# A change to a kernel

A Trainium2 kernel in raw Bass. Each change is traced through the code before it is run; then its result is given, and at the end why.

## The inputs

From the reference program:

~~~python
kernel_name = 'mk_flamingo_gated_d1_seqx_r4_baa6c3'
~~~

The reference program's inputs, by name, type and shape:

~~~text
x: float32 [64, 128, 256]
ctx_1024: float32 [64, 128, 256]
mask_BxS2_bf0: bool [64, 128]
g_xattn: float32 [1]
g_ffn: float32 [1]
L0_xattn_Wq: float32 [256, 1024]
L0_xattn_Wk: float32 [256, 1024]
L0_xattn_Wv: float32 [256, 1024]
L0_xattn_Wo: float32 [1024, 256]
L0_xattn_bo: float32 [256]
L0_ffn_w_gate: float32 [768, 256]
L0_ffn_w_up: float32 [768, 256]
L0_ffn_w_down: float32 [256, 768]
~~~

## The kernel

This version passes the check below. Parts that the changes do not touch are left out, as marked.

~~~python
from contextlib import ExitStack
import concourse.bass as bass
from concourse import mybir
ALU = mybir.AluOpType
ACT = mybir.ActivationFunctionType
F32 = mybir.dt.float32
F32R = mybir.dt.float32r
I16 = mybir.dt.int16
U16 = mybir.dt.uint16
U8 = mybir.dt.uint8
X = mybir.AxisListType.X
P = 128
NB = 4
HD = 64
# ... lines 15 to 24 left out
def wait(eng, s, n):
    if not isinstance(n, int) or n > 0:
        eng.wait_ge(s, n)
class Handover:
    def __init__(self, nc, st, G, D, KC, IC):
        def sb(name, shape, dt=F32):
            return st.enter_context(nc.sbuf_tensor(name, shape, dt, side="right"))
        def sem(name):
            return st.enter_context(nc.semaphore(name))
# ... lines 34 to 37 left out
        self.banks = [st.enter_context(nc.psum_tensor(n, [P, NB * P], F32)) for n in ("trans", "pv")]
# ... lines 39 to 42 left out
def attention(nc, x, ctx, mask, g_xattn, wq, wk, wv, wo, bo, w_ffn, ident, ones, x1_d, xn2_d, w_raw, amax_x, wd, hand):
    B, S, D = x.shape
    INNER = wq.shape[1]
    assert S == P and D == 2 * P and INNER % P == 0 and B % NB == 0
    KC = D // P
    NC = INNER // P
    G = B // NB
    U = G * NC
    T = NB * P
    VH = 512
# ... lines 53 to 80 stand in the diff
        def sem(name):
            return st.enter_context(nc.semaphore(name))
        w_hi = [sb(f"w{n}_hi", [P, KC * INNER], F32R) for n in "qkvo"]
# ... lines 84 to 92 left out
        v_sb = sb("v_sb", [P, NB, INNER])
        masked = sb("masked", [P, 2, NB, P])
        prob = sb("prob", [P, 2, 2, NB, P])
        probT = sb("probT", [P, 2, NB, P])
        neg_max = sb("neg_max", [P, 2, NB])
        psums = sb("psums", [P, 2, NB])
        rsums = sb("rsums", [P, 2, NB])
# ... lines 100 to 104 left out
        x1, xn2, x1_stored, xn2_stored = hand.x1, hand.xn2, hand.x1_stored, hand.xn2_stored
# ... lines 106 to 113 left out
        m_sum, m_dif, v_sum, m_sq, v_eps = (sb(n, [P, NB]) for n in ("m_sum", "m_dif", "v_sum", "m_sq", "v_eps"))
        rstd = sb("rstd", [P, NB])
        rstd2 = sb("rstd2", [P, NB])
# ... lines 117 to 122 stand in the diff
        w_loaded = [sem(f"w_loaded{i}") for i in range(len(PIECES))]
        w_high = sem("w_high")
        w_ready = sem("w_ready")
# ... lines 126 to 139 left out
        projected = [sem(f"projected{b}") for b in range(2)]
        copied = [sem(f"copied{b}") for b in range(2)]
        high_done = sem("high_done")
        scored = sem("scored")
        masked_done = sem("masked_done")
        max_done = sem("max_done")
        exp_done = sem("exp_done")
# ... lines 147 to 153 stand in the diff
        x1_ready = sem("x1_ready")
        wo_done = sem("wo_done")
        stats2_done = sem("stats2_done")
# ... lines 157 to 164 left out
        ffn_copied = sem("ffn_copied")
# ... lines 166 to 173 left out
        def wait_x1(eng, g):
            if isinstance(g, int) and g == 0:
                return
            eng.wait_ge(x1_ready, 2 * g)
        def drive(eng, step):
            for c in range(NC):
                step(0, c)
            with eng.Fori(1, G - 1) as i:
                for c in range(NC):
                    step(i, c)
            for c in range(NC):
# ... lines 185 to 195 stand in the diff
        def parts(g, c):
            u = g * NC + c
            if not isinstance(g, int):
                return u, True, True, True, True
            return u, u < U, 0 < u <= U, 2 <= u < U + 2, g < G - 1
        def w_stage(n):
            if n == 2:
                return v_sb[:, 2:2 + KC, :]
            a = w_raw[:, (n % 2) * KC * INNER:(n % 2 + 1) * KC * INNER] if n < 2 else w_raw[:, 0:KC * INNER]
            return a.rearrange("p (k n) -> p k n", k=KC if n < 2 else 1)
# ... lines 206 to 211 stand in the diff
        block = st.enter_context(nc.Block())
        @block.sync
        def _(sp):
# ... lines 215 to 218 left out
            def load_mask(g):
                rows = mask[bass.ds(g * NB, NB)].rearrange("(o b) k -> o b k", o=1)
                sp.dma_start(mask_u8[:], rows.broadcast_to([P, NB, P])).then_inc(mask_loaded, 16)
            def load_w(i):
                n, lo, hi = PIECES[i]
                if n < 3:
                    src = (wq, wk, wv)[n].rearrange("(c p) n -> p c n", p=P)[:, :, lo:hi]
                    to = staged(i)
                else:
                    src = wo.rearrange("(c p) n -> p c n", p=P)
                    to = w_raw[:, 0:KC * INNER].rearrange("p (c n) -> p c n", n=wo.shape[1])
                sp.dma_start(to, src).then_inc(w_loaded[i], 16)
# ... lines 231 to 241 left out
            sp.wait_ge(w_ready, 4)
# ... lines 243 to 248 left out
            def load_next(g):
                sp.wait_ge(mask_ready, g + 1)
                sp.wait_ge(projected[1], nth(g, 1)[1])
# ... lines 252 to 256 left out
            sp.wait_ge(w_ready, len(PIECES))
# ... lines 258 to 265 left out
            for b in range(2):
                sp.wait_ge(xn2_stored, 16 * (b + 1))
                sp.dma_start(hand.xin[:, b], xn2_d[:, b]).then_inc(hand.x_loaded[b], 16)
            store(G - 1)
        @block.gpsimd
        def _(gp):
            gp.memset(ident[:], 0.0).then_inc(ident_zero, 1)
# ... lines 273 to 278 left out
            for low in range(2):
                rows = slice(low * HALF, (low + 1) * HALF)
# ... lines 281 to 293 left out
            def step(g, c):
                u, new, soft, old, more = parts(g, c)
                if soft:
                    for h in range(2):
                        gp.wait_ge(recip_done, 2 * (u - 1) + h + 1)
                        pr = prob[:, (c + 1) % 2, h]
                        gp.tensor_tensor(pr, pr, rsums[:, h, :].rearrange("p (b o) -> p b o", o=1).broadcast_to([P, NB, P]),
                                         ALU.mult).then_inc(normed, 1)
# ... lines 302 to 306 left out
                if c == YC + 1 and new and not (isinstance(g, int) and g == 0):
                    make_rstd2(g - 1)
                if c == 5 and new and more:
# ... lines 310 to 315 left out
            for h in range(2):
                gp.wait_ge(recip_done, 2 * (U - 1) + h + 1)
                pr = prob[:, (NC - 1) % 2, h]
                gp.tensor_tensor(pr, pr, rsums[:, h, :].rearrange("p (b o) -> p b o", o=1).broadcast_to([P, NB, P]),
                                 ALU.mult).then_inc(normed, 1)
            make_rstd2(G - 1)
        @block.scalar
        def _(act):
            def w_high_part(i):
                act.wait_ge(w_loaded[i], 16)
                nc.scalar.activation(w_part(w_hi, i), staged(i), ACT.Copy).then_inc(w_high, 1)
            def high(g, i, n):
                b, before = nth(g, i)
# ... lines 329 to 347 stand in the diff
                    act.wait_ge(projected[b], before + 1)
                    wait(act, scored, 2 * u)
                    nc.scalar.activation(qT[:], proj[b][:], ACT.Copy, scale=SCALE).then_inc(copied[b], 1)
                nxt = c == NC - 1 and new and more
                ts = jobs_of(c, "t")
                if nxt:
                    for i, n in ts[:KC]:
# ... lines 355 to 360 stand in the diff
                    act.wait_ge(projected[b], before + 1)
                    wait(act, scored, 2 * u)
# ... lines 363 to 371 stand in the diff
                    wait(act, wo_done, u - 2)
                    nc.scalar.activation(o_hi[:], pv[:], ACT.Copy).then_inc(out_high, 1)
                if isinstance(g, int) and g == 0 and c < 3:
# ... lines 375 to 379 left out
            w_high_part(2)
            w_high_part(3)
# ... lines 382 to 407 stand in the diff
            def w_low_part(i):
                dve.wait_ge(w_high, i + 1)
                nc.vector.tensor_tensor(w_part(w_lo, i), staged(i), w_part(w_hi, i).bitcast(F32), ALU.subtract).then_inc(w_ready, 1)
# ... lines 411 to 435 left out
            def low(g, i, n, high_before):
                b, before = nth(g, i)
                dve.wait_ge(high_done, high_before + 1)
                nc.vector.tensor_tensor(t_lo[n // KC][:, n % KC, :], proj[b][:], t_hi[n // KC][:, n % KC, :].bitcast(F32),
                                        ALU.subtract).then_inc(copied[b], 1)
            def step(g, c):
                u, new, soft, old, more = parts(g, c)
                nxt = c == NC - 1 and new and more
                if soft:
                    for h in range(2):
                        n = 2 * (u - 1) + h + 1
                        dve.wait_ge(scored, n)
                        wait(dve, exp_done, NB * (n - 2))
                        nc.vector.tensor_tensor(masked[:, h], score[h][:], mask_add[:], ALU.add).then_inc(masked_done, 1)
                        dve.wait_ge(masked_done, n)
                        nc.vector.tensor_reduce(neg_max[:, h, :], masked[:, h], X, ALU.max, negate=True).then_inc(max_done, 1)
                        if nxt:
                            low(g, *jobs_of(c, "t")[h], 2 * KC * (g + 1) + h)
                if c == 0 and new:
                    dve.wait_ge(mask_loaded, 16 * (g + 1))
                    if isinstance(g, int) and g == 0:
                        dve.wait_ge(consts, 4)
                    for e in range(2):
                        last = nc.vector.scalar_tensor_tensor(mask_add[:, e::2], mask_u8[:, e::2], -FMAX,
                                                              causal[:, e:e + 1].broadcast_to([P, NB // 2, P]),
# ... lines 461 to 470 stand in the diff
                    nc.vector.reciprocal(rsums[:, 0, :], psums[:, 0, :]).then_inc(recip_done, 1)
                if new:
                    for i, n in jobs_of(c, "v"):
                        b, before = nth(g, i)
# ... lines 475 to 480 stand in the diff
                    layernorm_moments(g + 1)
                if c == 6 and new and more:
# ... lines 483 to 492 stand in the diff
                    dve.wait_ge(out_high, u - 1)
                    wait(dve, wo_done, u - 2)
                    nc.vector.tensor_tensor(o_lo[:], hand.banks[1][:], o_hi[:].bitcast(F32), ALU.subtract).then_inc(out_split, 1)
                if isinstance(g, int):
                    for work, n in beside.get((g, c), []):
                        work(n)
                if c == YC and new and not (isinstance(g, int) and g == 0):
                    second_stats(g - 1)
                if c == 4 and new and more:
                    layernorm_stats(g + 1)
                if c == YC + 3 and new and not (isinstance(g, int) and g == 0):
                    second_norm(g - 1)
                if c == NC - 1 and new and more and not (isinstance(g, int) and g == 0):
# ... lines 506 to 511 left out
            def weight_scales(n):
# ... lines 513 to 518 left out
                nc.vector.reciprocal(w_inv[:], w_scale[:]).then_inc(dequantised, 1)
# ... lines 520 to 535 left out
            def residual(g):
                dve.wait_ge(xres_ready, g)
                wait(dve, x1_stored, 16 * (g - 1))
                dve.wait_ge(wo_done, NC * g)
                for n in range(2):
                    rows = slice(n * NB // 2, (n + 1) * NB // 2)
                    nc.vector.scalar_tensor_tensor(x1[:, rows], y[:, rows], tg[:, 0:1],
                                                   xres[:, rows], ALU.mult, ALU.add).then_inc(x1_ready, 1)
# ... lines 544 to 560 left out
            for h in range(2):
                nc.vector.memset(score[h][:], 0.0).then_inc(score_zero, 1)
            w_low_part(0)
            normalise(0)
            w_low_part(1)
            for n in range(2 * KC):
                low(-1, first_job(n), n, n)
# ... lines 568 to 577 stand in the diff
                nc.vector.reciprocal(rsums[:, h, :], psums[:, h, :]).then_inc(recip_done, 1)
            def ffn_low_part(n):
                dve.wait_ge(ffn_high, n + 1)
                to, bank = ffn_weights(n, 1)
                nc.vector.tensor_tensor(to, bank, ffn_weights(n, 0)[0].bitcast(F32), ALU.subtract).then_inc(ffn_copied, 1)
            for h in range(2):
                n = 2 * (U - 1) + h + 1
                dve.wait_ge(scored, n)
                dve.wait_ge(exp_done, NB * (n - 2))
# ... lines 587 to 601 stand in the diff
            dve.wait_ge(xres_ready, G)
            dve.wait_ge(x1_stored, 16 * (G - 1))
            for n in range(2):
                rows = slice(n * NB // 2, (n + 1) * NB // 2)
                dve.wait_ge(half_out, n + 1)
                nc.vector.scalar_tensor_tensor(x1[:, rows], y[:, rows], tg[:, 0:1],
                                               xres[:, rows], ALU.mult, ALU.add).then_inc(x1_ready, 1)
            second_stats(G - 1)
            second_max(G - 2).then_inc(max_taken, 1)
# ... lines 611 to 617 stand in the diff
            pe.wait_ge(consts, 1)
            def product(b, before, stat, mov, n=KC):
                wait(pe, copied[b], before)
                passes = [(k, s, m) for k in range(n) for s, m in split(0, 1)]
                for j, (k, s, m) in enumerate(passes):
                    last = nc.tensor.matmul(proj[b][:], stat(s, k), mov(m, k), start=(j == 0), stop=(j == len(passes) - 1))
                last.then_inc(projected[b], 1)
            def weights_left(g, c, i, n):
                b, before = nth(g, i)
                w, t = (w_hi[n], w_lo[n]), (t_hi[n], t_lo[n])
                product(b, before, lambda s, k: w[s][:, k * INNER + c * P:k * INNER + (c + 1) * P], lambda m, k: t[m][:, k, :])
            def value(g, i, n):
                b, before = nth(g, i)
                e, half = n % NB, n // NB
                t, w = (t_hi[1], t_lo[1]), (w_hi[2], w_lo[2])
                product(b, before, lambda s, k: t[s][:, k, e * P:(e + 1) * P],
                        lambda m, k: w[m][:, k * INNER + half * VH:k * INNER + (half + 1) * VH])
            def transpose_in(g, i, n):
                b, before = nth(g, i)
                if n == 0:
                    pe.wait_ge(xn_ready, g + 2)
                if n == KC:
                    pe.wait_ge(ctx_loaded, 16 * (g + 2))
                wait(pe, copied[b], before)
                src = (xn, ctx_in)[n // KC]
# ... lines 643 to 654 stand in the diff
                    b, before = nth(g, i)
# ... lines 656 to 664 stand in the diff
                        scores_free(*then)
                    for h in range(2):
                        last = nc.tensor.matmul(pv[h * HD:(h + 1) * HD, b, :], v_sb[:, b, c * P + h * HD:c * P + (h + 1) * HD],
                                                probT[:, h, b, :], start=True, stop=True)
                last.then_inc(pv_done, 1)
            def scores(g, c, u):
                rows = [slice(h * HD, (h + 1) * HD) for h in range(2)]
                if isinstance(u, int) and u == 0:
                    pe.wait_ge(score_zero, 2)
                for b in range(NB):
                    late = 1 - b % 2
                    for half in (late, 1 - late):
                        keys = P if half == late else HALF
                        at = b * P + half * HALF
                        for h in range(2):
                            last = nc.tensor.matmul(score[h][half * HALF:(half + 1) * HALF, b, 0:keys], qT[rows[h], at:at + HALF],
                                                    kT[rows[h], b * P:b * P + keys], start=True, stop=True)
                            if b == NB - 1 and half != late:
                                last.then_inc(scored, 1)
            def out_product(u, c, o=(o_hi, o_lo), end=False):
                pe.wait_ge(out_split, u + 1)
                w = (w_hi[3], w_lo[3])
                for e in range(NB):
                    if end and e == NB // 2:
                        last.then_inc(half_out, 1)
                    for j, (s, m) in enumerate(split(0, 1)):
                        last = nc.tensor.matmul(y[:, e, :], o[s][:, e * P:(e + 1) * P], w[m][:, c * D:(c + 1) * D],
                                                start=(c == 0 and j == 0 and e % 2 == 0), stop=(c == NC - 1 and j == 2), skip_group_check=True)
                last.then_inc(half_out if end else wo_done, 1)
            def step(g, c):
                u, new, soft, old, more = parts(g, c)
                co = (c - 2) % NC
                nxt = c == NC - 1 and new and more
# ... lines 698 to 714 stand in the diff
                        wait_x1(pe, g)
# ... lines 716 to 740 stand in the diff
                    scores(g, c, u)
            for n in range(11 * NB):
                nc.tensor.transpose(trans[:, n % NB, :], ident[:], ident[:])
            for n in range(2 * KC):
                transpose_in(-1, first_job(n), n)
# ... lines 746 to 756 stand in the diff
                        at = W1 + (h * HI + e) * D + k * P
                    else:
# ... lines 759 to 786 stand in the diff
    with eng.Fori(1, G // 2 - 1) as i:
        step(2 * i, 0, False)
        step(2 * i + 1, 1, False)
    step(G - 2, 0, False)
    step(G - 1, 1, True)
def product(nc, bank, stat, mov, KC):
    passes = [(k, s, m) for k in range(KC) for s, m in split(0, 1)]
    for j, (k, s, m) in enumerate(passes):
        last = nc.tensor.matmul(bank, stat(s, k), mov(m, k), start=(j == 0), stop=(j == len(passes) - 1))
    return last
def gate_products(nc, w_raw, ident, ones, xn2_d, n_x_d, gate_d, wup, n_x, xT, stage, amax_x, ext_gate, s_x, G, hand):
    I, KC = wup[0].shape[2], wup[0].shape[1]
    D = KC * P
    IC, T = I // P, NB * P
    RING = IC
    W1 = IC * D
    with ExitStack() as st:
        def sb(name, shape, dt=F32):
            return st.enter_context(nc.sbuf_tensor(name, shape, dt))
        def sem(name):
            return st.enter_context(nc.semaphore(name))
        wgate, xin, x_loaded, x_transposed = hand.wgate, hand.xin, hand.x_loaded, hand.x_transposed
# ... lines 809 to 839 left out
        def _(sp):
# ... lines 841 to 853 left out
            sp.wait_ge(hand.x1_stored, 16 * G)
            sp.wait_ge(hand.xn2_stored, 16 * G)
# ... lines 856 to 864 left out
        def _(act):
            for n in range(len(w_jobs)):
                act.wait_ge(w_transposed, n + 1)
                to, bank = weights(n, 0)
                nc.scalar.activation(to, bank, ACT.Copy).then_inc(w_high, 1)
            def quantise_x(t):
                wait(act, x_split, 2 * t)
                for k in range(KC):
                    act.wait_ge(x_transposed, KC * t + k + 1)
                    nc.scalar.activation(n_full[:, k, :], tr[k][:], ACT.Copy, scale=inv_x[:, 0:1]).then_inc(x_int, 1)
            def widen_x(t, b, part):
                wait(act, product_done, IC * (t - 1))
                act.wait_ge(x_split, 2 * t + part + 1)
                nc.scalar.activation(xT[b][part][:], n_x[:, b, part], ACT.Copy).then_inc(x_ready, 1)
            def step(t, b, last):
                if not last:
                    quantise_x(t + 1)
                for n in range(IC):
# ... lines 883 to 886 left out
                    nc.scalar.activation(stage[b][:, n * T:(n + 1) * T], ring[n][:], ACT.Copy).then_inc(staged, 1)
# ... lines 888 to 891 left out
            for k in range(KC):
                for part in range(2):
# ... lines 894 to 897 left out
                    nc.scalar.activation(xT[0][part][:, k, :], n_x[:, 0, part, k, :], ACT.Copy).then_inc(first_ready if k < KC - 1 else x_ready, 1)
            two_buffers(act, G, step)
        @block.vector
        def _(dve):
# ... lines 902 to 908 left out
            v.reciprocal(inv_x[:], s_x[:]).then_inc(scale_step, 1)
            dve.wait_ge(scale_step, 2)
            def low_part(n):
                dve.wait_ge(w_high, n + 1)
                to, bank = weights(n, 1)
                v.tensor_tensor(to, bank, weights(n, 0)[0].bitcast(F32), ALU.subtract).then_inc(w_copied, 1)
# ... lines 915 to 939 left out
        def _(pe):
            for n, (k, h) in enumerate(w_jobs):
                if n == 0:
                    pe.wait_ge(amax_local, 1)
                    nc.tensor.transpose(ring[0][0:1, 0:P], a1[:], ident[:]).then_inc(amax_row, 1)
# ... lines 945 to 958 left out
            def step(t, b, last):
                first = isinstance(t, int) and t == 0
# ... lines 961 to 989 left out
def gate_scales(nc, ident, ones, gate_d, last_gate, ext_gate, s_x, s_g, k_g, k_p, s_p, G, N):
    with ExitStack() as st:
        def sb(name, shape, dt=F32):
            return st.enter_context(nc.sbuf_tensor(name, shape, dt))
        def sem(name):
            return st.enter_context(nc.semaphore(name))
# ... lines 996 to 999 left out
        rows = st.enter_context(nc.psum_tensor("rows_g", [P, P], F32))
# ... lines 1001 to 1019 left out
        with ExitStack() as st1:
            block = st1.enter_context(nc.Block())
            @block.tensor
            def _(pe):
                pe.wait_ge(local, 2)
                nc.tensor.transpose(rows[0:2, :], a1[:], ident[:]).then_inc(row_done, 1)
# ... lines 1026 to 1028 left out
            def _(act):
# ... lines 1030 to 1032 left out
            def _(dve):
# ... lines 1034 to 1042 left out
                v.tensor_reduce(tops[:], rows[0:2, :], X, ALU.max).then_inc(top_done, 1)
                dve.wait_ge(top_done, 1)
                v.tensor_scalar(spread[:], ident[0:2, 0:2], tops[:, 0:1], None, ALU.mult).then_inc(spread_done, 1)
# ... lines 1046 to 1059 left out
        with ExitStack() as st2:
# ... lines 1061 to 1068 left out
            loaded, rounded, sig_done, sig_int, prod_done, reduced, am_local, am_row, am_topped, am_all = (
                st2.enter_context(nc.semaphore(n)) for n in
# ... lines 1071 to 1075 left out
            def _(sp):
# ... lines 1077 to 1084 left out
            def _(pe):
                pe.wait_ge(slow_known, 1)
                with if_slow(pe):
                    pe.wait_ge(am_local, 1)
                    nc.tensor.transpose(rows[0:1, :], am1[:], ident[:]).then_inc(am_row, 1)
# ... lines 1090 to 1092 left out
            def _(act):
                act.wait_ge(slow_known, 1)
                with if_slow(act):
                    with act.Fori(0, G) as t:
                        act.wait_ge(loaded, 16 * t + 16)
                        nc.scalar.activation(n_g[:], gate[:], ACT.Copy, scale=k_g[:, 0:1]).then_inc(rounded, 1)
# ... lines 1099 to 1101 left out
            def _(dve):
                v = nc.vector
                dve.wait_ge(slow_known, 1)
                with if_slow(dve):
# ... lines 1106 to 1116 left out
                    v.tensor_reduce(am_top[:], rows[0:1, :], X, ALU.max).then_inc(am_topped, 1)
# ... lines 1118 to 1132 left out
    KC, T = wup[0].shape[1], NB * P
    for e in range(2):
        n = 2 * i + e
        last = product(nc, pair[:, e * T:(e + 1) * T], lambda s, k: wup[s][:, k, n * P:(n + 1) * P],
                       lambda m, k: xT[m][:, k, :], KC)
# ... lines 1138 to 1150 left out
def up_products(nc, n_x_d, gate_d, up_d, wup, n_x, xT, gate, sig, n_s, stage, n_p, ahead, amax_up, s_g, k_g, k_p, G, IC):
    T = NB * P
    KC = wup[0].shape[1]
# ... lines 1154 to 1156 left out
    with ExitStack() as st:
        def sb(name, shape, dt=F32):
            return st.enter_context(nc.sbuf_tensor(name, shape, dt))
        def sem(name):
            return st.enter_context(nc.semaphore(name))
# ... lines 1162 to 1183 left out
        def before(t, r, q):
# ... lines 1185 to 1188 left out
        def _(sp):
# ... lines 1190 to 1214 left out
        def _(act):
            def round_gate(t, h):
                wait(act, gate_loaded[h], 16 * t)
                wait(act, silu_int[h], t)
                nc.scalar.activation(n_g[:, h], gate[:, h], ACT.Copy, scale=k_g[:, 0:1]).then_inc(rounded[h], 1)
# ... lines 1220 to 1227 left out
            def keep(t, r, q, i):
# ... lines 1229 to 1233 left out
                to = stage[1 if isinstance(t, int) and t == G - 1 else 0]
                nc.scalar.activation(to[:, i * PN:(i + 1) * PN], pair[((r * PAIRS + i) % RING)][:], ACT.Copy).then_inc(staged, 1)
            def step(t, r, q):
                first = isinstance(t, int) and t == 0
# ... lines 1238 to 1251 left out
        def _(dve):
# ... lines 1253 to 1273 left out
        def _(gp):
# ... lines 1275 to 1286 left out
        def _(pe):
# ... lines 1288 to 1301 left out
def hidden_max(nc, ident, ones, n_x_d, n_u_d, up_d, wup, n_x, xT, up, n_u, hid, n_p, ahead, prefetch, amax_up, amax_hid, s_x, s_p, s_hid, G, N):
    KC, T = wup[0].shape[1], NB * P
# ... lines 1304 to 1314 left out
    def step_of(p):
        kind, n = order[p]
# ... lines 1317 to 1322 left out
    with ExitStack() as st:
        def sb(name, shape, dt=F32):
            return st.enter_context(nc.sbuf_tensor(name, shape, dt))
        def sem(name):
            return st.enter_context(nc.semaphore(name))
# ... lines 1328 to 1348 left out
        def _(sp):
# ... lines 1350 to 1367 left out
        def _(act):
# ... lines 1369 to 1390 left out
        def _(gp):
# ... lines 1392 to 1397 left out
        def _(dve):
# ... lines 1399 to 1439 left out
        def _(pe):
# ... lines 1441 to 1464 left out
def down_products(nc, loads, g_ffn, ident, ones, n_h, n_low, res, n_p, wd, out, amax_hid, s_hid, G, IC):
    D = wd[0].shape[1] // IC
    KC, T = D // P, NB * P
# ... lines 1468 to 1470 left out
    with ExitStack() as st:
        def sb(name, shape, dt=F32):
            return st.enter_context(nc.sbuf_tensor(name, shape, dt))
        def sem(name):
            return st.enter_context(nc.semaphore(name))
# ... lines 1476 to 1507 left out
        def _(sp):
# ... lines 1509 to 1531 left out
        def _(act):
# ... lines 1533 to 1555 left out
        def _(dve):
# ... lines 1557 to 1578 left out
            def result(t, b):
# ... lines 1580 to 1582 left out
                for h in range(2):
                    rows = slice(h * NB // 2, (h + 1) * NB // 2)
# ... lines 1585 to 1616 left out
        def _(pe):
# ... lines 1618 to 1646 left out
def program(nc, x, ctx, mask, g_xattn, g_ffn, wq, wk, wv, wo, bo, w_gate, w_up, w_down, out):
    B, S, D = x.shape
    I = w_up.shape[0]
    G, IC, KC, T = B // NB, I // P, D // P, NB * P
# ... lines 1651 to 1653 left out
        return nc.dram_tensor(name, shape, dt, kind="Internal").ap()
# ... lines 1655 to 1660 left out
    with ExitStack() as st:
        def sb(name, shape, dt=F32):
            return st.enter_context(nc.sbuf_tensor(name, shape, dt))
# ... lines 1664 to 1668 left out
        ident = sb("ident", [P, P])
# ... lines 1670 to 1673 left out
        hand = Handover(nc, before_n_p, G, D, KC, IC)
# ... lines 1675 to 1677 left out
        with ExitStack() as st1:
            def sb1(name, shape, dt=F32, side="left"):
                return st1.enter_context(nc.sbuf_tensor(name, shape, dt, side=side))
# ... lines 1681 to 1729 left out
~~~

## The check

Each version is built for the chip and then run in the instruction-level simulator with its race detector on. The run must end, and the outputs must be finite and agree with the reference within bounds. A version can fail by a data race, a semaphore race, a deadlock, NaN or inf, wrong values, a read of memory that it has not written, or a refusal by the build. The simulator fills memory that was never written with NaN and refuses most reads of bytes that still belong to an earlier tile.

## Change 1, to the kernel above

~~~diff
--- before.py
+++ after.py
@@ -53,28 +53,35 @@
     HALF = P // 2
     assert NC == 8 and INNER == 2 * VH
     YC = 3
+    V_JOBS = [(0,), (1, 2), (3,), (4,), (5,), (6,), (7,), ()]
     jobs = []
     for c in range(NC):
-        jobs += [(c, "q", 0)]
+        jobs += [(c, "turn", 0), (c, "q", 0)]
         if c == NC - 1:
             jobs += [(c, "t", n) for n in range(KC)]
-        jobs += [(c, "k", 0)]
-        if c < 2:
-            jobs += [(c, "v", 2 * c), (c, "v", 2 * c + 1)]
-        elif c < 6:
-            jobs += [(c, "v", NB + c - 2)]
+        jobs += [(c, "v", n) for n in V_JOBS[c]] + [(c, "k", 0)]
     jobs += [(NC - 1, "t", n) for n in range(KC, 2 * KC)]
     NJ = len(jobs)
     FIRST = 2 * KC
-    last_k = jobs.index((NC - 1, "k", 0))
     assert NJ % 2 == 0 and FIRST % 2 == 0
     def first_job(n):
         return NJ - FIRST + n
     def jobs_of(c, kind):
         return [(i, n) for i, (cc, k, n) in enumerate(jobs) if cc == c and k == kind]
+    no_turn = [jobs.index((c, "turn", 0)) for c in range(2)]
+    no_input = [i for i, (_, kind, _) in enumerate(jobs) if kind == "t"]
     def nth(g, i):
-        skipped = KC // 2 if isinstance(g, int) and g == G - 1 and i == last_k else 0
-        return i % 2, (FIRST + i) // 2 + (NJ // 2) * g - skipped
+        left_out = [a for a in no_turn if not isinstance(g, int) or g > 0 or g == 0 and a < i]
+        if isinstance(g, int) and g >= G - 1:
+            left_out += [a for a in no_input if g == G or a < i]
+        return i % 2, (FIRST + i) // 2 + (NJ // 2) * g - sum(a % 2 == i % 2 for a in left_out)
+    def turn_job(u):
+        if not isinstance(u, int):
+            return None
+        if u >= U:
+            b, before = nth(G, 0)
+            return b, before + u - U
+        return nth(u // NC, jobs_of(u % NC, "turn")[0][0])
     with ExitStack() as st:
         def sb(name, shape, dt=F32):
             return st.enter_context(nc.sbuf_tensor(name, shape, dt))
@@ -117,6 +124,8 @@
         mhalf = sb("mhalf", [P, NB])
         proj = [st.enter_context(nc.psum_tensor(f"proj{b}", [P, T], F32)) for b in range(2)]
         score = [st.enter_context(nc.psum_tensor(f"score{h}", [P, NB, P], F32)) for h in range(2)]
+        def halves(a):
+            return a[:].rearrange("p (h b q) -> p h b q", h=2, b=NB)
         trans, pv = (a[:].rearrange("p (b q) -> p b q", b=NB) for a in hand.banks)
         y = st.enter_context(nc.psum_tensor("y", [P, NB, D], F32))
         PIECES = [(0, 0, P), (1, 0, P), (2, 0, VH), (0, P, INNER), (1, P, INNER), (2, VH, INNER), (3, 0, KC * INNER)]
@@ -147,7 +156,7 @@
         recip_done = sem("recip_done")
         normed = sem("normed")
         transposed = sem("transposed")
-        probT_copied = [sem(f"probT_copied{h}") for h in range(2)]
+        first_copied = sem("first_copied")
         pv_done = sem("pv_done")
         out_high = sem("out_high")
         out_split = sem("out_split")
@@ -185,11 +194,11 @@
                 step(G - 1, c)
         HI = W1 // (KC * P) // 2
         ffn_jobs = [("gate", k, h) for k in range(KC) for h in range(2)] + [("down", i, 0) for i in range(HI)]
-        ffn_banks = [proj[0][:], proj[1][:]] + [a[:].rearrange("p b q -> p (b q)") for a in score]
+        ffn_banks = [proj[1][:]] + [a[:].rearrange("p b q -> p (b q)") for a in score]
         last_hi, last_lo = t_hi[0][:, 0, :], t_lo[0][:, 0, :]
         def ffn_weights(n, part):
             kind, k, h = ffn_jobs[n]
-            bank = ffn_banks[n % 4]
+            bank = ffn_banks[n % 3]
             if kind == "gate":
                 return hand.wgate[part][:, k, h * HI * P:(h + 1) * HI * P], bank[:, 0:HI * P]
             return wd[part][:, 2 * k * D:(2 * k + 2) * D], bank
@@ -206,6 +215,8 @@
         def w_part(a, i):
             n, lo, hi = PIECES[i]
             return a[n][:].rearrange("p (k n) -> p k n", k=KC if n < 3 else 1)[:, :, lo:hi]
+        def turn_bank(g, c, u):
+            return turn_job(u) if isinstance(u, int) else nth(g, jobs_of(c, "turn")[0][0])
         def staged(i):
             n, lo, hi = PIECES[i]
             return w_stage(n)[:, :, lo:hi]
@@ -329,19 +340,23 @@
                 act.wait_ge(projected[b], before + 1)
                 nc.scalar.activation(t_hi[n // KC][:, n % KC, :], proj[b][:], ACT.Copy).then_inc(high_done, 1)
             def exps(u, c, h):
-                wait(act, transposed, 2 * (u - 2) + h + 1)
+                wait(act, transposed, u - 1)
                 act.wait_ge(max_done, 2 * u + h + 1)
                 wait(act, normed, 2 * (u - 1) + h + 1)
                 for b in range(NB):
                     nc.scalar.activation(prob[:, c % 2, h, b, :], masked[:, h, b, :], ACT.Exp,
                                          bias=neg_max[:, h, b:b + 1],
                                          accum_out=psums[:, h, b:b + 1]).then_inc(exp_done, 1)
+            def copy_turned(u, b, before):
+                act.wait_ge(transposed, u + 1)
+                wait(act, pv_done, u)
+                nc.scalar.activation(probT[:, :, :, 0:HALF], halves(hand.banks[0]), ACT.Copy).then_inc(first_copied, 1)
+                act.wait_ge(projected[b], before + 1)
+                nc.scalar.activation(probT[:, :, :, HALF:P], halves(proj[b]), ACT.Copy).then_inc(copied[b], 1)
             def step(g, c):
                 u, new, soft, old, more = parts(g, c)
                 if old:
-                    act.wait_ge(transposed, 2 * (u - 2) + 1)
-                    wait(act, pv_done, u - 2)
-                    nc.scalar.activation(probT[:, 0], trans[:], ACT.Copy).then_inc(probT_copied[0], 1)
+                    copy_turned(u - 2, *turn_bank(g, c, u))
                 if new:
                     (i, _), = jobs_of(c, "q")
                     b, before = nth(g, i)
@@ -355,6 +370,7 @@
                         high(g, i, n)
                 if soft:
                     exps(u - 1, c + 1, 0)
+                    exps(u - 1, c + 1, 1)
                 if new:
                     (i, _), = jobs_of(c, "k")
                     b, before = nth(g, i)
@@ -363,9 +379,6 @@
                     nc.scalar.activation(kT[:], proj[b][:], ACT.Copy).then_inc(copied[b], 1)
                 if nxt:
                     high(g, *ts[KC])
-                if soft:
-                    exps(u - 1, c + 1, 1)
-                if nxt:
                     high(g, *ts[KC + 1])
                 if old:
                     act.wait_ge(pv_done, u - 1)
@@ -382,26 +395,22 @@
             act.wait_ge(small_loaded, 32)
             nc.scalar.activation(tg[:], tg[:], ACT.Tanh).then_inc(gate_ready, 1)
             drive(act, step)
-            def first_probT(u):
-                act.wait_ge(transposed, 2 * u + 1)
-                act.wait_ge(pv_done, u)
-                nc.scalar.activation(probT[:, 0], trans[:], ACT.Copy).then_inc(probT_copied[0], 1)
             def ffn_high_part(n):
                 act.wait_ge(ffn_transposed, n + 1)
                 to, bank = ffn_weights(n, 0)
                 nc.scalar.activation(to, bank, ACT.Copy).then_inc(ffn_high, 1)
-            first_probT(U - 2)
+            copy_turned(U - 2, *turn_job(U))
             exps(U - 1, NC - 1, 0)
             exps(U - 1, NC - 1, 1)
             act.wait_ge(pv_done, U - 1)
             act.wait_ge(wo_done, U - 2)
             nc.scalar.activation(o_hi[:], pv[:], ACT.Copy).then_inc(out_high, 1)
-            first_probT(U - 1)
-            for n in range(4):
+            copy_turned(U - 1, *turn_job(U + 1))
+            for n in range(3):
                 ffn_high_part(n)
             act.wait_ge(pv_done, U)
             nc.scalar.activation(last_hi, hand.banks[1][:], ACT.Copy).then_inc(out_high, 1)
-            for n in range(4, len(ffn_jobs)):
+            for n in range(3, len(ffn_jobs)):
                 ffn_high_part(n)
         @block.vector
         def _(dve):
@@ -461,10 +470,6 @@
                                                               ALU.mult, ALU.min)
                     last.then_inc(mask_ready, 1)
                     dve.wait_ge(mask_ready, g + 1)
-                if old:
-                    dve.wait_ge(transposed, 2 * (u - 2) + 2)
-                    wait(dve, pv_done, u - 2)
-                    nc.vector.tensor_copy(probT[:, 1], trans[:]).then_inc(probT_copied[1], 1)
                 if soft:
                     dve.wait_ge(exp_done, NB * (2 * (u - 1) + 1))
                     wait(dve, normed, 2 * (u - 1) - 1)
@@ -475,6 +480,10 @@
                         dve.wait_ge(projected[b], before + 1)
                         cols = slice((n // NB) * VH, (n // NB + 1) * VH)
                         nc.vector.tensor_copy(v_sb[:, n % NB, cols], proj[b][:]).then_inc(copied[b], 1)
+                if soft:
+                    dve.wait_ge(exp_done, NB * (2 * (u - 1) + 2))
+                    wait(dve, normed, 2 * (u - 1))
+                    nc.vector.reciprocal(rsums[:, 1, :], psums[:, 1, :]).then_inc(recip_done, 1)
                 if nxt:
                     low(g, *jobs_of(c, "t")[KC], 2 * KC * (g + 1) + KC)
                 if c == 5 and new and more:
@@ -483,10 +492,6 @@
                     normalise(g + 1)
                 if c == 2 and not (isinstance(g, int) and g == 0):
                     residual(g)
-                if soft:
-                    dve.wait_ge(exp_done, NB * (2 * (u - 1) + 2))
-                    wait(dve, normed, 2 * (u - 1))
-                    nc.vector.reciprocal(rsums[:, 1, :], psums[:, 1, :]).then_inc(recip_done, 1)
                 if nxt:
                     low(g, *jobs_of(c, "t")[KC + 1], 2 * KC * (g + 1) + KC + 1)
                 if old:
@@ -568,10 +573,6 @@
             w_low_part(2)
             w_low_part(3)
             drive(dve, step)
-            def second_probT(u):
-                dve.wait_ge(transposed, 2 * u + 2)
-                dve.wait_ge(pv_done, u)
-                nc.vector.tensor_copy(probT[:, 1], trans[:]).then_inc(probT_copied[1], 1)
             def reciprocals(u, h):
                 dve.wait_ge(exp_done, NB * (2 * u + h + 1))
                 dve.wait_ge(normed, 2 * u + h - 1)
@@ -587,15 +588,12 @@
                 nc.vector.tensor_tensor(masked[:, h], score[h][:], mask_add[:], ALU.add).then_inc(masked_done, 1)
                 dve.wait_ge(masked_done, n)
                 nc.vector.tensor_reduce(neg_max[:, h, :], masked[:, h], X, ALU.max, negate=True).then_inc(max_done, 1)
-            second_probT(U - 2)
             reciprocals(U - 1, 0)
             reciprocals(U - 1, 1)
             dve.wait_ge(out_high, U - 1)
             dve.wait_ge(wo_done, U - 2)
             nc.vector.tensor_tensor(o_lo[:], hand.banks[1][:], o_hi[:].bitcast(F32), ALU.subtract).then_inc(out_split, 1)
-            ffn_low_part(0)
-            second_probT(U - 1)
-            for n in range(1, 4):
+            for n in range(3):
                 ffn_low_part(n)
             dve.wait_ge(out_high, U)
             nc.vector.tensor_tensor(last_lo, hand.banks[1][:], last_hi.bitcast(F32), ALU.subtract).then_inc(out_split, 1)
@@ -611,7 +609,7 @@
             dve.wait_ge(max_taken, 1)
             second_norm(G - 1)
             second_max(G - 1)
-            for n in range(4, len(ffn_jobs)):
+            for n in range(3, len(ffn_jobs)):
                 ffn_low_part(n)
         @block.tensor
         def _(pe):
@@ -643,12 +641,18 @@
                 for e in range(NB):
                     last = nc.tensor.transpose(proj[b][:, e * P:(e + 1) * P], src[:, e, (n % KC) * P:(n % KC + 1) * P], ident[:])
                 last.then_inc(projected[b], 1)
-            def transpose_prob(u, c, h):
-                pe.wait_ge(normed, 2 * u + h + 1)
-                wait(pe, probT_copied[1 - h], u + h)
-                for b in range(NB):
-                    last = nc.tensor.transpose(trans[:, b, :], prob[:, c % 2, h, b, :], ident[:])
-                last.then_inc(transposed, 1)
+            def transpose_prob(u, c, b, before):
+                pe.wait_ge(normed, 2 * u + 2)
+                wait(pe, first_copied, u)
+                wait(pe, copied[b], before)
+                to = [halves(a) for a in (hand.banks[0], proj[b])]
+                for e in range(NB):
+                    for h in range(2):
+                        for r in range(2):
+                            rows = slice(r * HALF, (r + 1) * HALF)
+                            last = nc.tensor.transpose(to[r][:, h, e, :], prob[rows, c % 2, h, e, :], ident[rows, rows])
+                            if e == NB - 1 and h == 1:
+                                last.then_inc(projected[b] if r else transposed, 1)
             def scores_free(g, c, u):
                 for kind in "qk":
                     (i, _), = jobs_of(c, kind)
@@ -656,9 +660,9 @@
                     pe.wait_ge(copied[b], before + 1)
                 for h in range(2):
                     wait(pe, masked_done, 2 * (u - 1) + h + 1)
-            def times_v(u, c, then=None):
-                for h in range(2):
-                    pe.wait_ge(probT_copied[h], u + 1)
+            def times_v(u, c, b, before, then=None):
+                pe.wait_ge(first_copied, u + 1)
+                pe.wait_ge(copied[b], before + 1)
                 wait(pe, out_split, u)
                 for b in range(NB):
                     if then is not None and b == NB - 1:
@@ -698,17 +702,16 @@
                 ts = jobs_of(c, "t")
                 first = isinstance(g, int) and g == 0 and c == 0
                 second = isinstance(g, int) and g == 0 and c == 1
-                third = isinstance(g, int) and g == 0 and c == 2
                 oldest = not isinstance(g, int) or 3 <= u < U + 3
                 if first or second:
                     pe.wait_ge(w_ready, 1 if first else 4)
                 if old:
-                    transpose_prob(u - 2, co, 0)
+                    transpose_prob(u - 2, co, *turn_bank(g, c, u))
                 if new:
                     weights_left(g, c, jobs_of(c, "q")[0][0], 0)
                 if nxt:
                     transpose_in(g, *ts[0])
-                if oldest and c != NC - 2:
+                if oldest:
                     if isinstance(g, int) and u == 3:
                         pe.wait_ge(w_ready, 7)
                     if c == 3:
@@ -716,25 +719,20 @@
                     out_product(u - 3, (c - 3) % NC)
                 if nxt:
                     transpose_in(g, *ts[1])
-                if first or second:
-                    pe.wait_ge(w_ready, 2 if first else 5)
-                if new:
-                    weights_left(g, c, jobs_of(c, "k")[0][0], 1)
-                if old:
-                    transpose_prob(u - 2, co, 1)
-                if nxt:
-                    transpose_in(g, *ts[2])
-                if oldest and c == NC - 2:
-                    out_product(u - 3, (c - 3) % NC)
-                if first or third:
-                    pe.wait_ge(w_ready, 3 if first else 6)
+                if first:
+                    pe.wait_ge(w_ready, 3)
                 if new:
                     for i, n in jobs_of(c, "v"):
                         value(g, i, n)
+                if second:
+                    pe.wait_ge(w_ready, 5)
+                if new:
+                    weights_left(g, c, jobs_of(c, "k")[0][0], 1)
                 if nxt:
+                    transpose_in(g, *ts[2])
                     transpose_in(g, *ts[3])
                 if old:
-                    times_v(u - 2, co, (g, c, u) if new else None)
+                    times_v(u - 2, co, *turn_bank(g, c, u), (g, c, u) if new else None)
                 if new:
                     if not old:
                         scores_free(g, c, u)
@@ -746,11 +744,11 @@
             drive(pe, step)
             def ffn_transpose(n):
                 kind, k, h = ffn_jobs[n]
-                bank = ffn_banks[n % 4]
-                if n in (2, 3):
-                    pe.wait_ge(masked_done, 2 * (U - 1) + n - 1)
-                if n >= 4:
-                    pe.wait_ge(ffn_copied, n - 3)
+                bank = ffn_banks[n % 3]
+                if n in (1, 2):
+                    pe.wait_ge(masked_done, 2 * (U - 1) + n)
+                if n >= 3:
+                    pe.wait_ge(ffn_copied, n - 2)
                 pe.wait_ge(dequantised, 10 if kind == "gate" else 15)
                 for e in range(HI if kind == "gate" else 4):
                     if kind == "gate":
@@ -759,28 +757,26 @@
                         at = 2 * W1 + (e % 2) * (W1 // KC) + (2 * k + e // 2) * P
                     last = nc.tensor.transpose(bank[:, e * P:(e + 1) * P], w_raw[:, at:at + P], ident[:])
                 last.then_inc(ffn_transposed, 1)
-            transpose_prob(U - 2, NC - 2, 0)
+            transpose_prob(U - 2, NC - 2, *turn_job(U))
             out_product(U - 3, NC - 3)
-            transpose_prob(U - 2, NC - 2, 1)
-            for n in range(4):
+            for n in range(3):
                 ffn_transpose(n)
-            times_v(U - 2, NC - 2)
-            transpose_prob(U - 1, NC - 1, 0)
-            transpose_prob(U - 1, NC - 1, 1)
-            times_v(U - 1, NC - 1)
+            times_v(U - 2, NC - 2, *turn_job(U))
+            transpose_prob(U - 1, NC - 1, *turn_job(U + 1))
+            times_v(U - 1, NC - 1, *turn_job(U + 1))
             out_product(U - 2, NC - 2)
             out_product(U - 1, NC - 1, (last_hi, last_lo), True)
             pe.wait_ge(hand.x_loaded[0], 16)
             for k in range(KC):
                 if k == 0:
-                    pe.wait_ge(probT_copied[1], U)
+                    pe.wait_ge(first_copied, U)
                 for e in range(NB):
                     last = nc.tensor.transpose(hand.banks[k][:, e * P:(e + 1) * P], hand.xin[:, 0, e, k * P:(k + 1) * P], ident[:])
                 last.then_inc(hand.x_transposed, 1)
-            for n in range(4, len(ffn_jobs)):
+            for n in range(3, len(ffn_jobs)):
                 ffn_transpose(n)
             for n in range(7 * NB):
-                nc.tensor.transpose(score[1][:, n % NB, :], ident[:], ident[:])
+                nc.tensor.transpose(proj[0][:, n % NB * P:(n % NB + 1) * P], ident[:], ident[:])
 def two_buffers(eng, G, step):
     step(0, 0, False)
     step(1, 1, False)
~~~

### Trace

1. Hunks in order.
- Jobs: a "turn" job per c, v jobs respread by `V_JOBS`, v placed before k; `nth` subtracts unused jobs; `turn_job` is new.
- `halves` views a 512-column bank as [P,2,4,64].
- `first_copied` replaces `probT_copied`; `ffn_banks` drops `proj[0]`, so modulus 4 becomes 3; `turn_bank` is new.
- ACT: `copy_turned` makes both probT copies (trans, then proj[b]); both `exps` precede the k copy; the tail follows.
- DVE: the probT copies go, and the second reciprocal moves up behind the v copies.
- PE: `transpose_prob` splits queries by rows into trans and proj[b]; `times_v` waits on `first_copied` and `copied[b]`; `step` runs turn, q, out, v, k; `w_ready` waits move; tail and final warm transposes change bank.

2. Indices, with KC=2 and NC=8. c=0: turn 0, q 1, v 2, k 3. c=1: turn 4, q 5, v 6 and 7, k 8. c=2: turn 9, q 10, v 11, k 12. c=3: 13 to 16. c=4: 17 to 20. c=5: 21 to 24. c=6: turn 25, q 26, v 27, k 28. c=7: turn 29, q 30, t 31, t 32, k 33, then t 34 and 35. NJ=36, even. PE issues in this same order.

3. Are the counts of `nth` right? `first_job(0)` gives (4+32)//2-18=0 on bank 0. Group 0, q 1: bank 1, before 2, equal to two initial transposes. Turns 0 and 4 do not run in group 0 and both are even; for g>0 bank 0 loses 2. `nth(G,0)` is 2+18G-2-2 (t 32 and 34 absent), and bank 0 has really had 2+18G-4 uses. `turn_job(U+1)` adds one. The counts agree.

4. Does the SP wait `projected[1] >= nth(g,1)[1]` keep its meaning? The last bank-1 job before index 1 is t 35, the last context transpose. It does.

5. The split transpose. `prob[rows]` is [64,128] and `ident[rows,rows]` is [64,64] at the same start partition; the output is [128,64] on all partitions. r=0 goes to trans and r=1 to proj[b], so the two row tiles never share a bank. Eight blocks of 64 columns fill 512. Columns 0:64 and 64:128 of probT get the matching queries, so the mapping is right.

6. `transposed` rises at the last r=0 transpose, while the last r=1 one may still read prob. Could `exps` overwrite that slot? `exps(u-1)` reuses the slot of unit u-3, and ACT already waited on `projected[b]` for that unit in `copy_turned` one step earlier. Closed by `act.wait_ge(projected[b], before + 1)`.

7. probT and trans reuse: `wait(act, pv_done, u)` guards probT, `wait(pe, first_copied, u)` guards trans, `wait(pe, copied[b], before)` guards proj[b].

8. Deadlock at c=7? PE: turn, q, t0, out(u-3), t1, k, t2, t3. ACT: turned copy, q, high t0, high t1, exps, k, high t2, high t3. DVE: max 0, low t0, max 1, low t1, both reciprocals, low t2, low t3. k 33 needs t 31 copied, which DVE does before anything that needs k. out(u-3) needs `out_split` u-2, produced a step earlier. No cycle appears.

9. Weights. k at c=0 is behind `w_ready` 3. v 1 and v 2 use piece 2, already ready. v 4 at c=3 uses piece 5; the removed "third" wait of 6 is covered by `pe.wait_ge(w_ready, 7)` at u==3, ahead of value.

10. v_sb overwrites. Jobs n=4..7 write columns 512 and up from c=3; the last old reader of them is `times_v` of the previous c=7, at step c=1. Jobs n=0..3 write in c=0..2 after readers that ended at the previous step c=5. These hold.

11. v_sb first reads. `times_v` for unit c=0 runs at step c=2 and reads `v_sb[:, b, c * P + h * HD:...]` for b=0..3, which needs n=0,1,2,3. `V_JOBS[2]` is `(3,)`, so n=3 is multiplied in this very step (job 11, bank 1) and DVE writes `v_sb[:, 3, 0:512]` with `tensor_copy(...).then_inc(copied[b], 1)`. Formerly n=3 was a c=1 job. What does PE wait for before b=3?
- `pe.wait_ge(first_copied, u + 1)`: an ACT copy from the start of the step.
- `pe.wait_ge(copied[b], before + 1)` for turn 9: bank 1. In group 0, before is (4+9)//2=6, so 7; the v 11 copy makes it 8. Not covered.
- `out_split`: skipped for unit 0; in later groups it comes from a previous DVE step.
- `scores_free` before b=3: q 10 and k 12, both bank 0, both copied by ACT.
- `masked_done` 2(u-1)+h+1: done at the head of the DVE step, before the v copy.

12. Is there an indirect order? The k 12 product waits only on bank 0, that is q 10. ACT's k copy follows `exps(u-1)`, which needs `max_done` for u-1 and `normed` for u-2, both settled before DVE's v copy. The reciprocal after the v copy feeds `normed` for u-1, which PE first awaits at step 3. The next bank-1 job is turn 13, also step 3. PE queue order covers the v matmul but not DVE's evacuation of it. As the Trainium skill states in its architecture page, engines run independently and only a semaphore orders them. Nothing orders the DVE write of `v_sb[:,3,0:512]` with the PE read of `v_sb[:,3,0:64]` or `[:,3,64:128]`.

13. The same shape recurs at c=6: n=7 is job 27, bank 1; `times_v` of unit c=4 reads `v_sb[:,3,512:...]`; q 26 and k 28 are bank 0, and turn 25's count is one short. It occurs in every group.

14. Tail: `ffn_transpose(0)` writes proj[1] after the last k was copied, closed by `scores_free`; score banks wait on `masked_done` 2U-1 and 2U. `proj[0]` carries both last turns, the second behind `copied`. Nothing further found.

15. The forecast is a data race on v_sb, first at group 0, step c=2. The k product probably gives DVE time in practice, so values may come out right, but no wait enforces it and a race detector should report it. No deadlock or illegal operand is met sooner.

Verdict before the run: it fails with a data race (chance of passing: 8 in 100).

### Result

The version failed with a data race.

~~~text
RaceCondition: Single-core race (core 0)
READ(v_sb) without proper synchronization with prior op WRITE(v_sb) which is DVE instruction #44, but this READ is only synchronized with DVE instructions through #42.
Prior Instruction I-1272 : DVE TensorCopy wait:S[projected1]>=8 out=[dt.float32@v_sb_set+3072:[[4096, 128], [1, 512]]] in=[dt.float32@proj1_set:[[512, 128], [1, 512]]]  update:S[copied1]++1
Current Instruction I-2363 :  PE Matmult wait:S[masked_done]>=4 out=[dt.float32@pv_set+384:[[512, 64], [1, 128]]] in=[dt.float32@probT_set+384:[[1024, 128], [1, 128]], dt.float32@v_sb_set+3072:[[4096, 128], [1, 64]]] start_tensor_calc=True stop_tensor_calc=True tile_size=(128, 64) tile_position=(0, 0) 
~~~

## Trying a fix

Step 11 found this fault: offset 3072 is `v_sb[:, 3, 0:64]`. DVE #44, I-1272, takes v job 11 from `proj1`; PE I-2363 waits only `masked_done` >= 4 and is ordered through DVE #42. Step 13's n=7 at c=6 needs the same `copied[1]` wait.

~~~diff
--- before.py
+++ after.py
@@ -668,4 +668,8 @@
                     if then is not None and b == NB - 1:
                         scores_free(*then)
+                        for i, n in jobs_of(then[1], "v"):
+                            if n % NB == b:
+                                v_bank, v_before = nth(then[0], i)
+                                pe.wait_ge(copied[v_bank], v_before + 1)
                     for h in range(2):
                         last = nc.tensor.matmul(pv[h * HD:(h + 1) * HD, b, :], v_sb[:, b, c * P + h * HD:c * P + (h + 1) * HD],
~~~

Before block 3 is read, PE now waits for the copies of n=3 at c=2 and n=7 at c=6; in group 0 the first wait is `copied[1]` >= 8. DVE reaches them after the first reciprocal, whose exps need nothing later from PE, so no cycle is seen. The next bank-1 increment follows PE's wait. The main risk is a second fault, in left-out lines or the tail, that this race hid. Chance of passing: 84 in 100.

The patched version passed the check.

The run confirms that the wait on the value job's own count removes the race; it was not run on a chip. This cures the fault with no more order than needed: `n % NB == b` selects n=3 at c=2 and n=7 at c=6. The overlap of those DVE copies with block 3 of `times_v`, which it takes away, was the race itself; `V_JOBS` stays as changed. The c=6 wait had no run of its own. No other place shows.

## Why change 1 failed

The rule comes from the architecture page: engines synchronize only through semaphores, so PE queue order covers the value product but not its copy by DVE. A chip could read stale `v_sb` too (not run).

The old kernel issued n=3 at c=1 as job 7, and the c=2 k product, job 9 on the same bank, waited for that copy before `times_v`. `probT_copied[1]`, raised by DVE in its c=2 step, gave a second order. For n=7, job 19 at c=5, k job 21 at c=6 did the same.

The trace in hindsight. The forecast was right, by the right cause. Step 11 decided it, and the message bears out its counts. Step 12 argued rightly that no indirect order covers the pair. The c=6 case of step 13 is not named by the message, but the patched version waits there too. The timing remark in step 15 is a guess, not run.

To carry over. When a job table is respread so that a producer lands in the step that first consumes its block, compute the producer's own semaphore count and compare it with each wait in front of the read. If no wait reaches it, look for an order through another semaphore or engine before adding one. A wait on the same bank that is one count short covers the earlier jobs of that bank but not this producer.
